# Moving the first batch's layer-0 FFN output load, residual add and layernorm statistics from the start of the second attention phase to the end of the first

A Trainium2 kernel in raw Bass, reviewed for correctness before it was run.

## The reference

~~~python
import numpy as np
import jax
import jax.numpy as jnp
def _softmax(x, axis=-1):
    return jax.nn.softmax(x, axis=axis)
def _gelu(x):
    return jax.nn.gelu(x, approximate=True)
def _silu(x):
    return jax.nn.silu(x)
def _sigmoid(x):
    return jax.nn.sigmoid(x)
def _layernorm(x, axis=-1, eps=1e-05):
    m = jnp.mean(x, axis=axis, keepdims=True)
    v = jnp.var(x, axis=axis, keepdims=True)
    return (x - m) / jnp.sqrt(v + eps)
def _scatter_add(tgt, idx, src, axis=0):
    return tgt.at[idx].add(src)
def _segment_sum(src, seg, n):
    return jax.ops.segment_sum(src, seg, n)
kernel_name = 'mk_adj_ffn_d2_adj_r2_04e87b'
def setup_inputs(seed: int=0):
    np.random.seed(seed)
    _w = jnp.asarray
    def _rec_inputs():
        import jax
        import jax.numpy as jnp
        _gk = jax.random.key(seed)
        x = -0.0005207 + 1.001 * jax.random.normal(jax.random.fold_in(_gk, 1), (8, 1024, 128), jnp.float32)
        _a = jax.random.bernoulli(jax.random.fold_in(_gk, 2), 0.0078125, (8, 1024, 1024))
        adj = _a.astype(jnp.int32)
        return (x, adj)
    x, adj = _rec_inputs()
    def _L0_gnn_setup():
        import jax, jax.numpy as jnp
        import numpy as np
        B, N, F = (4, 1024, 128)
        NEG = -9000000000000000.0
        key = jax.random.key(seed)
        k1, k2, k3, k4 = jax.random.split(key, 4)
        x = jax.random.normal(k1, (B, N, F), dtype=jnp.float32)
        adj = jax.random.randint(k2, (B, N, N), 0, 2, dtype=jnp.int32)
        W = jax.random.normal(k3, (F, F), dtype=jnp.float32) * 0.07
        a = jax.random.normal(k4, (2 * F, 1), dtype=jnp.float32) * 0.07
        return {'x': x, 'adj': adj, 'W': W, 'a': a}
    _L0_gnn_all = _L0_gnn_setup()
    _L0_gnn_in = {k: v for k, v in _L0_gnn_all.items() if k in ('W', 'a')}
    del _L0_gnn_all
    def _L0_ffn_setup():
        import jax, jax.numpy as jnp
        import numpy as np
        E = 8
        K = 2
        D = 128
        H = 256
        DOUT = 128
        EPS = 1e-05
        key = jax.random.key(seed)
        ks = jax.random.split(key, 9)
        s = 0.02
        return {'x': jax.random.normal(ks[0], (4, 4096, D), jnp.float32), 'gamma': 1.0 + 0.05 * jax.random.normal(ks[1], (D,), jnp.float32), 'beta': 0.05 * jax.random.normal(ks[2], (D,), jnp.float32), 'Wr': 0.01 * jax.random.normal(ks[3], (D, E), jnp.float32), 'br': jnp.zeros((E,), jnp.float32), 'W1': s * jax.random.normal(ks[4], (E, D, H), jnp.float32), 'b1': s * jax.random.normal(ks[5], (E, H), jnp.float32), 'W2': s * jax.random.normal(ks[6], (E, H, DOUT), jnp.float32), 'b2': s * jax.random.normal(ks[7], (E, DOUT), jnp.float32)}
    _L0_ffn_all = _L0_ffn_setup()
    _L0_ffn_in = {k: v for k, v in _L0_ffn_all.items() if k in ('gamma', 'beta', 'Wr', 'br', 'W1', 'b1', 'W2', 'b2')}
    del _L0_ffn_all
    def _L1_gnn_setup():
        import jax, jax.numpy as jnp
        import numpy as np
        B, N, D_IN, D_OUT, H = (8, 512, 128, 128, 8)
        HD = D_OUT // H
        ALPHA = 0.2
        key = jax.random.key(seed)
        k1, k2, k3, k4 = jax.random.split(key, 4)
        h = jax.random.normal(k1, (B, N, D_IN), dtype=jnp.float32)
        adj_mask = jax.random.randint(k2, (B, N, N), 0, 2, dtype=jnp.int64)
        idx = jnp.arange(N)
        adj_mask = adj_mask.at[:, idx, idx].set(1)
        lim_W = float(np.sqrt(6.0 / (D_IN + D_OUT)))
        W = jax.random.uniform(k3, (D_IN, D_OUT), minval=-lim_W, maxval=lim_W, dtype=jnp.float32)
        lim_a = float(np.sqrt(6.0 / (2 * HD + 1)))
        a = jax.random.uniform(k4, (2 * HD,), minval=-lim_a, maxval=lim_a, dtype=jnp.float32)
        return {'h': h, 'adj_mask': adj_mask, 'W': W, 'a': a}
    _L1_gnn_all = _L1_gnn_setup()
    _L1_gnn_in = {k: v for k, v in _L1_gnn_all.items() if k in ('W', 'a')}
    del _L1_gnn_all
    def _L1_ffn_setup():
        import jax, jax.numpy as jnp
        import numpy as np
        TOP_K = 2
        LN_EPS = 1e-05
        key = jax.random.key(seed)
        ks = jax.random.split(key, 8)
        B, S, D, E, H = (16, 512, 128, 8, 512)
        x = jax.random.normal(ks[0], (B, S, D), dtype=jnp.float32)
        Wr = jax.random.normal(ks[1], (D, E), dtype=jnp.float32) * 0.1
        br = jnp.zeros((E,), dtype=jnp.float32)
        ln_g = jnp.ones((E, D), dtype=jnp.float32)
        ln_b = jnp.zeros((E, D), dtype=jnp.float32)
        W1 = jax.random.normal(ks[2], (E, D, H), dtype=jnp.float32) * (1.0 / np.sqrt(D))
        b1 = jnp.zeros((E, H), dtype=jnp.float32)
        W2 = jax.random.normal(ks[3], (E, H, D), dtype=jnp.float32) * (1.0 / np.sqrt(H))
        b2 = jnp.zeros((E, D), dtype=jnp.float32)
        return {'x': x, 'Wr': Wr, 'br': br, 'ln_g': ln_g, 'ln_b': ln_b, 'W1': W1, 'b1': b1, 'W2': W2, 'b2': b2}
    _L1_ffn_all = _L1_ffn_setup()
    _L1_ffn_in = {k: v for k, v in _L1_ffn_all.items() if k in ('Wr', 'br', 'ln_g', 'ln_b', 'W1', 'b1', 'W2', 'b2')}
    del _L1_ffn_all
    return {'x': x, 'adj': adj, 'L0_gnn_W': _L0_gnn_in['W'], 'L0_gnn_a': _L0_gnn_in['a'], 'L0_ffn_gamma': _L0_ffn_in['gamma'], 'L0_ffn_beta': _L0_ffn_in['beta'], 'L0_ffn_Wr': _L0_ffn_in['Wr'], 'L0_ffn_br': _L0_ffn_in['br'], 'L0_ffn_W1': _L0_ffn_in['W1'], 'L0_ffn_b1': _L0_ffn_in['b1'], 'L0_ffn_W2': _L0_ffn_in['W2'], 'L0_ffn_b2': _L0_ffn_in['b2'], 'L1_gnn_W': _L1_gnn_in['W'], 'L1_gnn_a': _L1_gnn_in['a'], 'L1_ffn_Wr': _L1_ffn_in['Wr'], 'L1_ffn_br': _L1_ffn_in['br'], 'L1_ffn_ln_g': _L1_ffn_in['ln_g'], 'L1_ffn_ln_b': _L1_ffn_in['ln_b'], 'L1_ffn_W1': _L1_ffn_in['W1'], 'L1_ffn_b1': _L1_ffn_in['b1'], 'L1_ffn_W2': _L1_ffn_in['W2'], 'L1_ffn_b2': _L1_ffn_in['b2']}
def reference(x, adj, L0_gnn_W, L0_gnn_a, L0_ffn_gamma, L0_ffn_beta, L0_ffn_Wr, L0_ffn_br, L0_ffn_W1, L0_ffn_b1, L0_ffn_W2, L0_ffn_b2, L1_gnn_W, L1_gnn_a, L1_ffn_Wr, L1_ffn_br, L1_ffn_ln_g, L1_ffn_ln_b, L1_ffn_W1, L1_ffn_b1, L1_ffn_W2, L1_ffn_b2):
    import jax
    import jax.numpy as jnp
    def _L0_gnn_ref(x, adj, W, a):
        import jax, jax.numpy as jnp
        import numpy as np
        B, N, F = (4, 1024, 128)
        NEG = -9000000000000000.0
        h = jnp.einsum('bnf,fg->bng', x, W)
        f_src = h @ a[:F, 0]
        f_dst = h @ a[F:, 0]
        e = jax.nn.relu(f_src[:, :, None] + f_dst[:, None, :])
        att = jnp.where(adj > 0, e, NEG)
        att = jax.nn.softmax(att, axis=2)
        h_prime = jnp.einsum('bnm,bmf->bnf', att, h)
        return jax.nn.elu(h_prime)
    def _L0_ffn_ref(x, gamma, beta, Wr, br, W1, b1, W2, b2):
        import jax, jax.numpy as jnp
        import numpy as np
        E = 8
        K = 2
        D = 128
        H = 256
        DOUT = 128
        EPS = 1e-05
        mu = jnp.mean(x, axis=-1, keepdims=True)
        var = jnp.mean(jnp.square(x - mu), axis=-1, keepdims=True)
        xn = (x - mu) * jax.lax.rsqrt(var + EPS) * gamma + beta
        logits = jnp.einsum('bsd,de->bse', xn, Wr) + br
        top_vals, top_idx = jax.lax.top_k(logits, K)
        w = jax.nn.softmax(top_vals, axis=-1)
        w_full = jnp.einsum('bsk,bske->bse', w, jax.nn.one_hot(top_idx, E, dtype=w.dtype))
        y = jnp.zeros(x.shape[:-1] + (DOUT,), x.dtype)
        for e in range(E):
            h = jax.nn.gelu(jnp.einsum('bsd,dh->bsh', xn, W1[e]) + b1[e], approximate=False)
            y_e = jnp.einsum('bsh,hd->bsd', h, W2[e]) + b2[e]
            y = y + y_e * w_full[..., e, None]
        return y
    def _L1_gnn_ref(h, adj_mask, W, a):
        import jax, jax.numpy as jnp
        import numpy as np
        B, N, D_IN, D_OUT, H = (8, 512, 128, 128, 8)
        HD = D_OUT // H
        ALPHA = 0.2
        b, n, _ = h.shape
        Wh = (h @ W).reshape(b, n, H, HD).transpose(0, 2, 1, 3)
        a1, a2 = (a[:HD], a[HD:])
        e1 = jnp.einsum('bhnd,d->bhn', Wh, a1)
        e2 = jnp.einsum('bhnd,d->bhn', Wh, a2)
        e = e1[:, :, :, None] + e2[:, :, None, :]
        mask = adj_mask[:, None, :, :] == 0
        e = jnp.where(mask, -jnp.inf, e)
        e = jnp.where(e >= 0, e, ALPHA * e)
        attn = jax.nn.softmax(e, axis=-1)
        h_prime = jnp.einsum('bhij,bhjd->bhid', attn, Wh)
        return h_prime.transpose(0, 2, 1, 3).reshape(b, n, D_OUT)
    def _L1_ffn_ref(x, Wr, br, ln_g, ln_b, W1, b1, W2, b2):
        import jax, jax.numpy as jnp
        import numpy as np
        TOP_K = 2
        LN_EPS = 1e-05
        B, S, D = x.shape
        N = B * S
        xt = x.reshape(N, D)
        logits = xt @ Wr + br
        probs = jax.nn.softmax(logits, axis=-1)
        top_p, top_idx = jax.lax.top_k(probs, TOP_K)
        weights = top_p / top_p.sum(axis=-1, keepdims=True)
        mu = xt.mean(axis=-1, keepdims=True)
        var = ((xt - mu) ** 2).mean(axis=-1, keepdims=True)
        xn = (xt - mu) * jax.lax.rsqrt(var + LN_EPS)
        xe = xn[None, :, :] * ln_g[:, None, :] + ln_b[:, None, :]
        h = jax.nn.gelu(jnp.einsum('end,edh->enh', xe, W1) + b1[:, None, :], approximate=False)
        y = jnp.einsum('enh,ehd->end', h, W2) + b2[:, None, :]
        y_tok = jnp.transpose(y, (1, 0, 2))
        sel = jnp.take_along_axis(y_tok, top_idx[:, :, None], axis=1)
        out = (weights[:, :, None] * sel).sum(axis=1)
        return out.reshape(B, S, D)
    x = x + _L0_gnn_ref(_layernorm(x, axis=-1), adj, L0_gnn_W, L0_gnn_a)
    x = x + _L0_ffn_ref(_layernorm(x, axis=-1), L0_ffn_gamma, L0_ffn_beta, L0_ffn_Wr, L0_ffn_br, L0_ffn_W1, L0_ffn_b1, L0_ffn_W2, L0_ffn_b2)
    x = x + _L1_gnn_ref(_layernorm(x, axis=-1), adj, L1_gnn_W, L1_gnn_a)
    x = x + _L1_ffn_ref(_layernorm(x, axis=-1), L1_ffn_Wr, L1_ffn_br, L1_ffn_ln_g, L1_ffn_ln_b, L1_ffn_W1, L1_ffn_b1, L1_ffn_W2, L1_ffn_b2)
    return x
_drawn_inputs = setup_inputs
def setup_inputs(seed=0):
    import zlib
    import numpy as np
    out = dict(_drawn_inputs(seed))
    spreads = {'L0_ffn_br': (0.0, 0.1),
     'L1_ffn_br': (0.0, 0.1),
     'L1_ffn_ln_g': (1.0, 0.2),
     'L1_ffn_ln_b': (0.0, 0.1),
     'L1_ffn_b1': (0.0, 0.1),
     'L1_ffn_b2': (0.0, 0.1)}
    factors = {'L0_ffn_gamma': 4.993, 'L0_ffn_beta': 3.989, 'L0_ffn_b1': 3.936}
    for name, (base, spread) in spreads.items():
        noise = np.random.default_rng([zlib.crc32(name.encode()), seed]).standard_normal(out[name].shape)
        drawn = base * np.exp(spread * noise) if base else spread * noise
        out[name] = jnp.asarray(drawn.astype(out[name].dtype))
    for name, factor in factors.items():
        out[name] = (out[name] * factor).astype(out[name].dtype)
    return out
~~~

## The kernel before

This version passed the check below.

Parts that the change does not touch are left out, as marked.

~~~python
import concourse.bass as bass
from concourse import mybir
from contextlib import ExitStack
P = 128
B, N, D = 8, 1024, 128
NT = N // P
HALF = N // 2
EPS = 1e-5
FP32, FP32R, BF16 = mybir.dt.float32, mybir.dt.float32r, mybir.dt.bfloat16
FP8, I32, U32 = mybir.dt.float8e4, mybir.dt.int32, mybir.dt.uint32
ALU = mybir.AluOpType
ACT = mybir.ActivationFunctionType
AX = mybir.AxisListType
def wait(eng, s, v):
    if not isinstance(v, int) or v > 0:
        eng.wait_ge(s, v)
def hold(eng, *waits):
    for s, v in waits:
        wait(eng, s, v)
    eng.nop(nofuse=True)
RW = 144
TB = 256
TT = TB // P
NB = B * N * 2 // TB + 7
ES = B * N + TB
DUMMY = 8 * ES
ROWS = DUMMY + TB
SKIP = 1 << 20
E = 8
NR = 12
EXW = 256 // P + 2 + D
MOST = B * N // TB
XB, YB = 18, 12
PLACED = (5, 7, B)
BLOCKS = (32, 16, NB - 48)
BEGIN = (0, 32, 48)
# ... lines 37 to 40 left out
def router(nc, sb, sem, K, L, px, Wr, br, W1, b1, W2, b2, gamma, beta, RB, ex, padt, G, over, tb):
    last = L == 1
    H = W1.shape[2]
    HB = H // P
    EX = HB + 2 + D
    x_sb, ident, tab = K["x"], K["ident"], K["tab"]
    rows_d, pk_d = K["xs_dram"], K["pk_dram"][L]
    S = lambda n: sem(f"r{L}_{n}")
    T = lambda n, s, d: sb(f"r{L}_{n}", s, d)
# ... lines 50 to 156 left out
    def pool_scatter(pool, c, k, t0=0, t1=NT):
# ... lines 158 to 161 left out
        for t in range(t0, t1):
            pool.indirect_dma_start(rows_d, bass.IndirectOffsetOnAxis(ap=pos[:, c % 2, k, t:t + 1], axis=0),
                                    row[:, c % RB, k, t, :], None, bounds_check=ROWS - 1, oob_is_err=False).then_inc(s_sc[c % RB], 16)
    def dve_setup(dve):
        dve.memset(ohb[:, :, :], 0.0).then_inc(s_k, 1)
        dve.memset(row[:, :, :, :, D:RW], 0.0).then_inc(s_k, 1)
        dve.wait_ge(s_c, 11)
        dve.tensor_copy(iota[:, :], iotai[:, 0:E]).then_inc(s_k, 1)
# ... lines 170 to 172 left out
        dve.tensor_copy(ids[:, :, :], idi[:, :, :]).then_inc(s_k, 1)
        dve.tensor_scalar(run0[:, :], iotai[:, 0:E], float(ES), None, ALU.mult).then_inc(s_k, 1)
        dve.tensor_scalar(run[:, :], iotai[:, 0:E], float(ES), None, ALU.mult).then_inc(s_k, 1)
        if last:
            dve.wait_ge(s_w, 32)
            dve.tensor_copy(wrg[:, :], wr[:, :]).then_inc(s_wrg, 1)
        else:
            dve.wait_ge(s_w, 64)
            dve.tensor_scalar(wrg[:, :], wr[:, :], gam[:, :], None, ALU.mult).then_inc(s_wrg, 1)
            dve.tensor_copy(betw[:, :], bet[:, :].to_broadcast([P, P])).then_inc(s_bw, 1)
        dve.wait_ge(s_k, 9)
# ... lines 184 to 188 left out
    def dve_statistics(dve, c):
        xt = lambda t: x_sb[:, c * NT + t, :]
        for t in range(NT):
            ins = dve.bn_stats(stats[:, t, :], xt(t))
        ins.then_inc(s_st, 1)
        hold(dve, (s_st, c + 1), (s_nb, c))
        for t in range(NT):
# ... lines 196 to 198 left out
        wait(dve, s_rs, c)
        dve.tensor_scalar(pwi[:, 0, :], mv[:, :, 1], 1.0 + EPS, EPS * EPS, ALU.mult, ALU.add).then_inc(s_v, 1)
        dve.tensor_scalar(vr[:, 0, :], mv[:, :, 1], EPS, None, ALU.add).then_inc(s_v, 1)
        dve.wait_ge(s_v, 2 * c + 2)
        dve.reciprocal(vr[:, 1, :], vr[:, 0, :]).then_inc(s_vr, 1)
        dve.wait_ge(s_vr, c + 1)
        dve.tensor_tensor(pwi[:, 1, :], pwi[:, 0, :], vr[:, 1, :], ALU.mult).then_inc(s_pwi, 1)
    def dve_shift(dve, c):
        dve.wait_ge(s_rs, c + 1)
        wait(dve, s_xl, 2 * (c - 1))
        dve.scalar_tensor_tensor(nb[:, c % 2, :], mv[:, :, 0], -1.0, pwo[:, c % 2, 0, :], ALU.mult, ALU.mult).then_inc(s_nb, 1)
    def dve_choose(dve, c):
        r0 = c * NR
# ... lines 212 to 243 left out
    def dve_place(dve, c):
        q, v = c % RB, c % 2
        wait(dve, s_sc[q], 256 * (c // RB))
        if RB > 2:
            wait(dve, s_sc[(c + 1) % RB], 256 * ((c + 1) // RB))
        dve.tensor_copy(row[:, q, :, :, D].bitcast(I32), ids[:, :, :]).then_inc(s_meta, 1)
        dve.wait_ge(s_e, c + 1)
        dve.tensor_scalar(wgt[:, 2, :], wgt[:, 1, :], 1.0, None, ALU.add).then_inc(s_t, 1)
        dve.wait_ge(s_t, 5 * c + 1)
        dve.reciprocal(row[:, q, 0, :, D + 1], wgt[:, 2, :]).then_inc(s_meta, 1)
        dve.wait_ge(s_meta, 3 * c + 2)
        dve.tensor_tensor(row[:, q, 1, :, D + 1], wgt[:, 1, :], row[:, q, 0, :, D + 1], ALU.mult).then_inc(s_meta, 1)
        dve.tensor_scalar(ids[:, :, :], ids[:, :, :], float(2 * N), None, ALU.add).then_inc(s_t, 1)
        dve.wait_ge(s_pf, c + 1)
        dve.tensor_tensor(pall[:, :, :], pfs[:, 0:NT, :], run[:, :].unsqueeze(1).to_broadcast([P, NT, E]), ALU.add).then_inc(s_t, 1)
# ... lines 259 to 267 left out
    def dve_table(dve, n):
# ... lines 269 to 307 left out
        dve.tensor_scalar(tab[:, 1, i0:i0 + k], start, float(TB), float(DUMMY), ALU.mult, ALU.min).then_inc(s_tab, 1)
        if not most:
            dve.tensor_tensor(cbi[:, :], cbi[:, :], nbk[:, :], ALU.subtract).then_inc(s_u, 1)
            dve.wait_ge(s_u, 5 * n + 2)
# ... lines 312 to 317 left out
    def pe_setup(pe):
        if not last:
            pe.wait_ge(s_bw, 1)
            pe.matmul(px[1][:, 0:E], betw[:, :], wr[:, :], start=True, stop=True).then_inc(s_brp, 1)
        pe.wait_ge(s_wrg, 1)
        pe.wait_ge(s_c, 11)
    def pe_transpose(pe, c, g):
# ... lines 325 to 327 left out
        else:
            wait(pe, s_pf, c)
            if c == 0 and not last:
                pe.wait_ge(s_br, 1)
        for t in range(4):
            ins = pe.transpose(px[g][:, t * P:(t + 1) * P], row[:, c % RB, 0, g * 4 + t, 0:D], ident[:, :])
        ins.then_inc(s_xp0, 1)
    def pe_logits(pe, c):
# ... lines 336 to 345 left out
    def act_normalise(act, c):
# ... lines 347 to 349 left out
        for t in range(NT):
            ins = act.activation(row[:, q, 0, t, 0:D], x_sb[:, c * NT + t, :], ACT.Identity, scale=pwo[:, v, 0, t:t + 1], bias=nb[:, v, t:t + 1])
            if t % 4 == 3:
                ins.then_inc(s_xl, 1)
    def act_copy(act, c):
        q = c % RB
        act.wait_ge(s_xl, c * 2 + 2)
        act.activation(row[:, q, 1, :, 0:D], row[:, q, 0, :, 0:D], ACT.Copy).then_inc(s_dup, 1)
    def act_evacuate(act, c, g):
        act.wait_ge(s_xp0, c * 2 + g + 1)
# ... lines 360 to 373 left out
    R.act_normalise, R.act_copy, R.act_evacuate, R.act_logits, R.act_prefix = act_normalise, act_copy, act_evacuate, act_logits, act_prefix
    R.row = row
    R.s_k, R.s_br, R.s_lgr, R.s_exd, R.s_pf = s_k, s_br, s_lgr, s_exd, s_pf
    return R
def expert_blocks(nc, sem, K, L, layer, R, mem, banks, WB):
    H = layer[2].shape[2]
    HB = H // P
    EX = HB + 2 + D
    NM = NB * HB
    AHEAD, SKEW = 3, 3
    last = L == 1
    x_sb, ident, tab = K["x"], K["ident"], K["tab"]
    rows_d, y_d, pk_d = K["xs_dram"], K["y_dram"], K["pk_dram"][L]
    S = lambda n: sem(f"f{L}_{n}")
    Xb, wp, w1h, w1l, XTf, XTh, XTl, g, yt, ys = (mem[n] for n in "Xb wp w1h w1l XTf XTh XTl g yt ys".split())
    w1 = [w[:, 0:H] for w in wp]
    w2 = [w[:, H:H + HB * D].rearrange("p (k d) -> p k d", d=D) for w in wp]
    ex = [w[:, H + HB * D:H + HB * D + EX] for w in wp]
    yb = mem.get("yb")
    hps = [b[:, 0:TB] for b in banks[0:3]]
    ops = [b[:, 0:TT * D].rearrange("p (r d) -> p r d", d=D) for b in banks[3:5]]
    xps = banks[5][:, 0:TB]
    s_X = [S(f"X{i}") for i in range(XB)]
    s_W = [S(f"W{i}") for i in range(WB)]
    s_xp, s_XT, s_XTl, s_wh, s_wl = S("xp"), S("XT"), S("XTl"), S("wh"), S("wl")
    s_h, s_g, s_y, s_yt, s_ysc = S("h"), S("g"), S("y"), S("yt"), S("ysc")
    s_ys = [S(f"ys{i}") for i in range(YB)]
    s_yl = [S(f"yl{i}") for i in range(4)]
    s_add, s_o = S("add"), S("out")
    class F:
        pass
    def sp_load(sp, i):
        e = sp.value_load(tab[0:1, 0, i:i + 1], min_val=0, max_val=E - 1)
        first = sp.value_load(tab[0:1, 1, i:i + 1], min_val=0, max_val=DUMMY)
        if i >= XB:
            sp.wait_ge(s_ys[(i - XB) % YB], 16 * TT * ((i - XB) // YB + 1))
        sp.dma_start(Xb[:, i % XB, :, :], rows_d[bass.ds(first, TB), :].rearrange("(p r) w -> p r w", r=TT)).then_inc(s_X[i % XB], 16)
        if i >= WB:
            sp.wait_ge(s_yt, i - WB + 1)
        sp.dma_start(wp[i % WB], pk_d[bass.ds(e, 1), :, :].rearrange("o p w -> (o p) w")).then_inc(s_W[i % WB], 16)
    def sp_finish(sp):
        for i in range(YB):
            sp.wait_ge(s_ys[i], 16 * TT * len(range(i, NB, YB)))
        for b in range(B if last else 0):
            wait(sp, s_add, 2 * (b - 3))
            sp.dma_start(yb[:, b % 4, :, :, :], y_d[b * N:(b + 1) * N, :, :].rearrange("(p t) k d -> p t k d", t=NT)).then_inc(s_yl[b % 4], 16)
    def act_finish(act):
        for b in range(B):
            act.wait_ge(s_add, 2 * b + 2)
            act.dma_start(K["out"][:, b, :, :], x_sb[:, b * NT:(b + 1) * NT, :]).then_inc(s_o, 16)
        act.wait_ge(s_o, 16 * B)
    def pool_blocks(pool, between):
        for i in range(NB):
            pool.wait_ge(s_ysc, i + 1)
            for r in range(TT):
                pool.indirect_dma_start(y_d.rearrange("n k d -> (n k) d"), bass.IndirectOffsetOnAxis(ap=Xb[:, i % XB, r, D:D + 1].bitcast(U32), axis=0),
                                        ys[:, i % YB, r, :], None, bounds_check=2 * B * N - 1, oob_is_err=False).then_inc(s_ys[i % YB], 16)
            between(i)
    def dve_blocks(dve, between):
# ... lines 433 to 447 left out
        for i in range(AHEAD):
            split_w(i)
            split_x(i)
        for i in range(NB):
            if i + AHEAD < NB:
                split_x(i + AHEAD)
                split_w(i + AHEAD)
            if i:
                gate_block(i - 1)
            between(i)
        gate_block(NB - 1)
    def dve_finish(dve):
        for b in range(B if last else 0):
            dve.wait_ge(s_yl[b % 4], 16 * (b // 4 + 1))
            xb = x_sb[:, b * NT:(b + 1) * NT, :]
            dve.tensor_tensor(xb, xb, yb[:, b % 4, :, 0, :], ALU.add).then_inc(s_add, 1)
            dve.wait_ge(s_add, 2 * b + 1)
            dve.tensor_tensor(xb, xb, yb[:, b % 4, :, 1, :], ALU.add).then_inc(s_add, 1)
    def pe_blocks(pe, before, between):
        def transpose_block(i):
            pe.wait_ge(s_X[i % XB], 16 * (i // XB + 1))
            wait(pe, s_XT, 2 * i)
            for r in range(TT):
                ins = pe.transpose(xps[:, r * P:(r + 1) * P], Xb[:, i % XB, r, 0:D], ident[:, :])
            ins.then_inc(s_xp, 1)
# ... lines 473 to 502 left out
    def act_blocks(act, between):
# ... lines 504 to 518 left out
        for m in range(NM):
# ... lines 520 to 527 left out
            if k == HB - 1:
                between(i)
    F.sp_load, F.sp_finish, F.pool_blocks, F.dve_blocks, F.dve_finish = sp_load, sp_finish, pool_blocks, dve_blocks, dve_finish
    F.pe_blocks, F.act_blocks, F.act_finish = pe_blocks, act_blocks, act_finish
    return F
# ... lines 533 to 546 left out
def block_memory(early, late, rounded, H, WB):
    HB = H // P
# ... lines 549 to 563 left out
def phase_gat0(nc, sb, pb, sem, K, x_dram, adj, W, a, layer, matrices):
    x_sb, mask_dram = K["x"], K["mask_dram"]
    early, spare = sb("early", [P, 12288], FP32), sb("spare", [P, 2 * NT * N // 4], FP32)
    with nc.sbuf_tensor("late", [P, 2 * NT * HALF], FP32) as late:
# ... lines 568 to 575 left out
    V = sb("V", [P, 2, NT, D + 1], FP32)
    Pt, _ = place(late, 0, [2, NT, HALF])
    u = sb("u", [P, 2, N], FP32)
    stats = sb("stats", [P, NT, 6], FP32)
    mv = sb("mv", [P, NT, 2], FP32)
    rstd = sb("rstd", [P, NT, 1], FP32)
    powc = sb("powc", [P, NT, 1], FP32)
# ... lines 583 to 589 left out
    WT = sb("WT", [P, D], FP32)
# ... lines 591 to 604 left out
    HG = [(0, 3), (3, 3), (6, 2)]
    out = [pb(f"attout{i}", [P, 512], FP32) for i in range(3)]
    CE = D + 2
    WB = 8
    mem, _ = block_memory(early, rest, rounded, layer[2].shape[2], WB)
    mem["ys"], _ = place(spare, 0, [YB, TT, D])
    R = router(nc, sb, sem, K, 0, sbc, *layer, RB=2,
# ... lines 612 to 614 left out
    F = expert_blocks(nc, sem, K, 0, layer, R, mem, banks, WB)
# ... lines 616 to 634 left out
    LAST, END = B - 1, B
# ... lines 636 to 638 left out
    with nc.Block() as block:
        @block.sync
        def _(sp):
            def load(c):
                for t in range(NT):
                    wait(sp, s_clip, (c - 1) * NT + t + 1)
                    sp.dma_start(raw[:, t, :], adj_v[bass.ds(c, 1), t, :, :].rearrange("o p j -> (o p) j")).then_inc(s_raw[t], 16)
            sp.dma_start(x_sb[:, 0:NT, :], x_v[:, 0, :, :]).then_inc(s_x0, 16)
            sp.dma_start(Wext[:, 0:D], W).then_inc(s_w, 16)
            sp.dma_start(a2[:, 0:1], a[0:D, :]).then_inc(s_w, 16)
            sp.dma_start(a2[:, 1:2], a[D:2 * D, :]).then_inc(s_w, 16)
            load(0)
            sp.dma_start(x_sb[:, NT:B * NT, :].rearrange("p (b t) d -> p b t d", t=NT), x_v[:, 1:B, :, :]).then_inc(s_xr, 16)
            R.sp_setup(sp)
            def pack(L):
# ... lines 654 to 687 left out
        def _(pool):
# ... lines 689 to 692 left out
            def deviation(c):
                pool.wait_ge(s_var, c + 1)
                pool.tensor_tensor(rstd[:, :, :], mv[:, :, 1:2], powc[:, :, :], ALU.pow).then_inc(s_rstd, 1)
            def step(b, r, q, done, work, prepare):
                if b == -1:
# ... lines 698 to 738 left out
        def _(dve):
# ... lines 740 to 752 left out
            def moments(c):
                xt = lambda t: x_sb[:, bass.ds(c * NT + t, 1), :].rearrange("p o d -> p (o d)")
                for t in range(NT):
                    ins = dve.bn_stats(stats[:, t, :], xt(t))
                ins.then_inc(s_stat, 1)
                hold(dve, (s_stat, c + 1))
                for t in range(NT):
                    ins = dve.bn_aggr(mv[:, t, :], stats[:, t, :])
                ins.then_inc(s_m, 1)
                dve.wait_ge(s_m, c + 1)
                dve.tensor_scalar(mv[:, :, 1:2], mv[:, :, 1:2], EPS, None, ALU.add).then_inc(s_var, 1)
            def normalise(c):
                xt = lambda t: x_sb[:, bass.ds(c * NT + t, 1), :].rearrange("p o d -> p (o d)")
                dve.wait_ge(s_rstd, c + 1)
                wait(dve, s_xp, c * 2)
                for t in range(NT):
                    ins = dve.tensor_scalar(xl[:, t, :], xt(t), mv[:, t, 0:1], rstd[:, t, :], ALU.subtract, ALU.mult)
                    if t % 4 == 3:
                        ins.then_inc(s_xl, 1)
# ... lines 772 to 776 left out
            def largest(c):
                dve.wait_ge(s_V, c * 3 + 3)
                dve.reduce_max(dmax[:, 0:1], dcol[:, :], AX.X).then_inc(s_dm, 1)
                dve.wait_ge(s_dm, c + 1)
                dve.tensor_scalar(diag[:, :], ident[:, :], dmax[:, 0:1], None, ALU.mult).then_inc(s_dg, 1)
                wait(dve, s_hs, c)
                dve.reduce_sum(vsum[:, :], V[:, c % 2, :, 0:D].rearrange("p t d -> p d t"), AX.X).then_inc(s_vs, 1)
            def collect_largest(c):
                dve.wait_ge(s_mx, c + 1)
                dve.reduce_max(dmax[:, 1:2], misc[:, 2 * P:3 * P], AX.X).then_inc(s_dM, 1)
                dve.wait_ge(s_dM, c + 1)
                dve.tensor_scalar(ndmax[:, :], dmax[:, 1:2], -1.0, None, ALU.mult).then_inc(s_nd, 1)
            def finish(b, s, g):
                t0, n = HG[g]
                d = out[g][:, 0:n * (D + 1)].rearrange("p (t c) -> p t c", c=D + 1)[:, :, D]
                dve.wait_ge(s_out, b * NT + t0 + n)
                dve.tensor_scalar(lone[:, t0:t0 + n], d, 0.0, None, ALU.is_equal).then_inc(s_den, 1)
                dve.wait_ge(s_den, b * 6 + 2 * g + 1)
                dve.scalar_tensor_tensor(den[:, t0:t0 + n], lone[:, t0:t0 + n], float(N), d, ALU.mult, ALU.add).then_inc(s_den, 1)
# ... lines 796 to 799 left out
            def update(b, s):
# ... lines 801 to 806 left out
                dve.wait_ge(s_full, b + 1)
                dve.tensor_scalar(neg[:, :, :], att[:, s, :, :], 0.0, None, ALU.min).then_inc(s_neg, 1)
                xb = x_sb[:, bass.ds(b * NT, NT), :].rearrange("p t d -> p (t d)")
                dve.scalar_tensor_tensor(xb, att[:, s, :, :].rearrange("p t d -> p (t d)"), 0.0, xb, ALU.max, ALU.add).then_inc(s_up, 1)
            def update_negative(b):
                xb = x_sb[:, bass.ds(b * NT, NT), :].rearrange("p t d -> p (t d)")
                dve.wait_ge(s_e, b + 1)
                dve.wait_ge(s_up, b * 2 + 1)
# ... lines 815 to 885 left out
                if i == 7:
                    R.dve_place(dve, B - 2)
                if i == 8:
                    R.dve_table(dve, 1)
                if i == 12:
                    R.dve_choose(dve, B - 1)
                if i == 16:
                    R.dve_place(dve, B - 1)
                if i == 17:
                    R.dve_table(dve, 2)
            hold(dve, (s_out, B * NT))
            F.dve_blocks(dve, between)
        @block.tensor
        def _(pe):
            pe.wait_ge(s_w, 48)
            pe.transpose(misc[:, 0:P], Wext[:, 0:D], ident[:, :]).then_inc(s_wt, 1)
            pe.wait_ge(s_dv, 1)
            pe.matmul(out[0][:, 0:2], WT[:, :], a2[:, :], start=True, stop=True).then_inc(s_wt, 1)
            pe.wait_ge(s_dv, 3)
            pe.wait_ge(s_setup, 3)
            def attend(b, s, t):
                pe.wait_ge(s_Pt[t // 4], b + 1)
                g = t // 3
                wait(pe, s_att, (b - 1) * NT + sum(HG[g]))
                c0 = (t - HG[g][0]) * (D + 1)
# ... lines 911 to 1116 left out
def phase_gat1(nc, sb, pb, sem, K, W, a, layer):
    NH, HD, ALPHA = 8, D // 8, 0.2
    C = HD + 1
    ONE = 0x38383838
    STEEP = 1e20
    BY_DVE = (2, 2, 2, 1) * (NH // 4)
    E2, E1R = slice(0, NH), slice(32, 32 + NH)
    x_sb, ident = K["x"], K["ident"]
    mask_dram = K["mask_dram"]
    S = lambda n: sem(f"g1_{n}")
    T = lambda n, s, d: sb(f"g1_{n}", s, d)
    early = T("early", [P, 11712], FP32)
    with nc.sbuf_tensor("g1_late", [P, 14528], FP32) as late:
        pass
    rounded, rest = reuse(sb, 14528, layer[2].shape[2])
    mask, G = [None, None], [None, None]
    mask[0], n = place(early, 0, [NT, N], FP8)
    G[0], n = place(early, n, [NT, NH, 3, 2 * C], BF16)
    g32, n = place(early, n, [NT, NH, 2 * C])
    xT, n = place(early, n, [2, N])
    xl, n = place(early, n, [NT, D])
    hV, n = place(early, n, [NT, D + 2 * NH])
    near, n = place(late, 0, [3, NT, N], FP8)
    mask[1], n = place(late, n, [NT, N], FP8)
    G[1], n = place(late, n, [NT, NH, 3, 2 * C], BF16)
    s_row, n = place(late, n, [3, N])
    e1T = T("e1T", [32 + NH, N], FP32)
    rows_dram = K["rows_dram"]
    stats = T("stats", [P, NT, 6], FP32)
    mv = T("mv", [P, B * NT, 2], FP32)
    rstd = T("rstd", [P, B * NT], FP32)
    powc = T("powc", [P, NT], FP32)
    y_d = K["y_dram"]
    Wext = T("Wext", [P, D + 2 * NH], FP32)
    ab = T("ab", [P, 2 * HD], FP32)
    We = T("We", [P, 32 + NH], FP32)
    ones8 = T("ones8", [NH, P], FP32)
    largest2 = T("largest2", [NH, 1], FP32)
    diag2 = T("diag2", [NH, NH], FP32)
    nd = T("nd", [P, 2, NT, NH], FP32)
    steep = T("steep", [P, 2, NT, NH], FP32)
    dmax = T("dmax", [P, NH], FP32)
    zz = T("zz", [P, 4, NT, NH], FP32)
    wtmp = zz[:, :, :, :].rearrange("p k t h -> p (k t h)").rearrange("p (k d) -> p k d", d=D)
    FF = T("FF", [P, 2, NT, NH], FP32)
    EE = T("EE", [P, 2, 2, NT, NH], FP32)
    parts = T("parts", [P, 2 * 3 * NT * NH * C], FP32)
    Af, Bf, n = [None, None], [None, None], 0
    for s in range(2):
        Af[s], n = place(parts, n, [NT, NH, C])
# ... lines 1167 to 1174 left out
    HG = [(0, 3), (3, 3), (6, 2)]
    CE = D + 2 * NH
    MX = e1_ps[:, 0, 0:NH]
    EX = layer[2].shape[2] // P + 2 + D
    WB, SOON = 8, 5
# ... lines 1180 to 1185 left out
    R = router(nc, sb, sem, K, 1, [e1_ps[:, 0, :], e1_ps[:, 1, :]], *layer, RB=2,
               ex=place(early, NT * N // 4, [E, EX])[0], padt=mem["padt"], G=mem["G"], over=mem["over"], tb=mem["tb"])
    yb, _ = place(R.row[:, :, :, :, :].rearrange("p q k t w -> p (q k t w)"), 0, [2, NT, 2, D])
    banks = [bp[0][:, 0, :], bp[0][:, 1, :], ap[:, :], bp[1][:, 0, :], bp[1][:, 1, :], misc[:, :]]
    F = expert_blocks(nc, sem, K, 1, layer, R, mem, banks, WB)
    s_c, s_w, s_ws, s_mask = S("c"), S("w"), S("ws"), S("mask")
    s_add, s_st, s_m, s_var, s_rstd, s_xl, s_xp, s_xT, s_hp, s_hV = (S(n) for n in "add st m var rstd xl xp xT hp hV".split())
    s_yl = [S(f"yl{i}") for i in range(2)]
    s_lo, s_dg, s_mx, s_dM, s_nd, s_zf, s_zd, s_z, s_F, s_E, s_we = (S(n) for n in "lo dg mx dM nd zf zd z F E we".split())
    s_gv, s_g32, s_hi, s_rem, s_mid, s_G = (S(n) for n in "gv g32 hi rem mid G".split())
    s_row_ready = [S(f"row{i}") for i in range(3)]
    s_e1p, s_e1, s_e1st, s_cmp, s_cmpA, s_near, s_bp, s_Bf, s_ap, s_Af = (S(n) for n in "e1p e1 e1st cmp cmpA near bp Bf ap Af".split())
    s_prod, s_sum, s_rden, s_on, s_x = (S(n) for n in "prod sum rden on x".split())
    E1, LARGEST, BROADCAST, EVAC_E1 = 1, 4, 5, 7
    NORM, TRANSPOSE, EVAC_XT, PROJECT, EVAC_H, STEEPNESS, EXPONENTS, FACTORS, SCALED, HIGH, MIDDLE, REMAINDER, LOW = \
# ... lines 1201 to 1218 left out
    def add(eng, b):
# ... lines 1220 to 1222 left out
        eng.wait_ge(s_on, b + 1)
        xb = x_sb[:, b * NT:(b + 1) * NT, :].rearrange("p t (h d) -> p t h d", d=HD)
        eng.tensor_tensor(xb, xb, onx, ALU.add).then_inc(s_x, 1)
    def steps(step):
        for b in range(-1, B + 1):
            ordinary = b < B - 1
            step(b, b - 2 if ordinary else -1, b - 3 if b < B else -1, 1 <= b <= B, 0 <= b < B, b <= B - 2)
    LAST, END = B - 1, B
    def ends(b):
        return b == B
    def more(b):
        return b < B - 2
    with nc.Block() as block:
        @block.sync
        def _(sp):
            def load_outputs(b):
                wait(sp, s_add, 2 * (b - 1))
                sp.dma_start(yb[:, b % 2, :, :, :], y_d[b * N:(b + 1) * N, :, :].rearrange("(p t) k d -> p t k d", t=NT)).then_inc(s_yl[b % 2], 16)
            load_outputs(0)
            sp.dma_start(Wext[:, 0:D], W).then_inc(s_w, 16)
            sp.dma_start(ab[:, :], a.rearrange("(o e) -> o e", o=1).to_broadcast([P, 2 * HD])).then_inc(s_w, 16)
            load_outputs(1)
            R.sp_setup(sp)
            def load_row(b, h):
                k = b * NH + h
                if h == 0:
                    sp.wait_ge(s_e1st, (b + 1) * 16)
                wait(sp, s_cmp, k - 2)
                wait(sp, s_cmpA, k - 2)
                sp.dma_start(s_row[:, k % 3, :], rows_dram[bass.ds(b, 1), h, :].to_broadcast([P, N])).then_inc(s_row_ready[k % 3], 16)
            def step(b, r, q, done, work, prepare):
                s = b % 2
                if work:
                    for h in range(4):
                        if b == 0 and h == 1:
                            load_outputs(5)
                            load_outputs(6)
                        load_row(b, h)
                if prepare:
# ... lines 1262 to 1266 left out
                if b == -1:
                    load_outputs(2)
                    load_outputs(3)
                    R.sp_params(sp)
                    load_outputs(4)
                if work:
                    for h in range(4, NH):
                        if b == 0 and h == 5:
                            load_outputs(7)
                        load_row(b, h)
                if prepare:
# ... lines 1278 to 1289 left out
                if i == BEGIN[2]:
                    R.sp_padded(sp)
                if i == SOON:
                    hold(sp, (s_ap, B * NH), (s_bp, B * NH))
                F.sp_load(sp, i)
            F.sp_finish(sp)
        @block.gpsimd
        def _(pool):
            pool.memset(ones8[:, :], 1.0).then_inc(s_c, 1)
            pool.memset(powc[:, :], -0.5).then_inc(s_c, 1)
            pool.wait_ge(s_c, 2)
            def deviation(c):
                pool.wait_ge(s_var, c + 1)
                pool.tensor_tensor(rstd[:, c * NT:(c + 1) * NT], mv[:, c * NT:(c + 1) * NT, 1], powc[:, :], ALU.pow).then_inc(s_rstd, 1)
            def step(b, r, q, done, work, prepare):
                s = b % 2
                if b == -1:
                    deviation(0)
                    R.pool_setup(pool)
                    for c in range(1, B):
                        deviation(c)
                if 0 <= r < B:
                    R.pool_roots(pool, r)
                if b == LAST:
                    R.pool_roots(pool, B - 3)
                if q >= 0:
                    R.pool_gate(pool, q)
                if done and not ends(b):
                    combine(pool, b - 1, 1 - s)
                if done and not ends(b):
                    add(pool, b - 1)
                if q >= 0:
# ... lines 1322 to 1346 left out
        def _(dve):
            dve.wait_ge(s_w, 32)
            for k in range(2):
                dve.tensor_tensor(wtmp[:, k, :].rearrange("p (h d) -> p h d", d=HD), Wext[:, 0:D].rearrange("p (h d) -> p h d", d=HD),
                                  ab[:, k * HD:(k + 1) * HD].unsqueeze(1).to_broadcast([P, NH, HD]), ALU.mult).then_inc(s_ws, 1)
            dve.wait_ge(s_ws, 2)
            for k in range(2):
                dve.reduce_sum(Wext[:, D + k * NH:D + (k + 1) * NH], wtmp[:, k, :].rearrange("p (h d) -> p h d", d=HD), AX.X).then_inc(s_ws, 1)
            dve.memset(We[:, :], 0.0).then_inc(s_we, 1)
            dve.wait_ge(s_ws, 4)
            dve.wait_ge(s_we, 1)
            dve.tensor_copy(We[:, E2], Wext[:, D + NH:CE]).then_inc(s_we, 1)
            dve.tensor_copy(We[:, E1R], Wext[:, D:D + NH]).then_inc(s_we, 1)
            def add_outputs(c):
                xb = x_sb[:, c * NT:(c + 1) * NT, :]
                dve.wait_ge(s_yl[c % 2], 16 * (c // 2 + 1))
                dve.tensor_tensor(xb, xb, yb[:, c % 2, :, 0, :], ALU.add).then_inc(s_add, 1)
                dve.wait_ge(s_add, 2 * c + 1)
                dve.tensor_tensor(xb, xb, yb[:, c % 2, :, 1, :], ALU.add).then_inc(s_add, 1)
                dve.wait_ge(s_add, 2 * c + 2)
                for t in range(NT):
                    ins = dve.bn_stats(stats[:, t, :], x_sb[:, c * NT + t, :])
                ins.then_inc(s_st, 1)
                dve.wait_ge(s_st, c + 1)
                for t in range(NT):
                    ins = dve.bn_aggr(mv[:, c * NT + t, :], stats[:, t, :])
                ins.then_inc(s_m, 1)
                dve.wait_ge(s_m, c + 1)
                dve.tensor_scalar(mv[:, c * NT:(c + 1) * NT, 1], mv[:, c * NT:(c + 1) * NT, 1], EPS, None, ALU.add).then_inc(s_var, 1)
            def normalise_at(c, n):
                xt = lambda t: x_sb[:, bass.ds(c * NT + t, 1), :].rearrange("p o d -> p (o d)")
                if n == NORM:
                    dve.wait_ge(s_rstd, c + 1)
                    wait(dve, s_xp, c * 2)
                    for t in range(NT):
                        ins = dve.tensor_scalar(xl[:, t, :], xt(t), mv[:, c * NT + t, 0:1], rstd[:, c * NT + t:c * NT + t + 1], ALU.subtract, ALU.mult)
                        if t % 4 == 3:
                            ins.then_inc(s_xl, 1)
            def prepare_at(c, f, n):
                e1, e2 = hV[:, :, D:D + NH], hV[:, :, D + NH:CE]
# ... lines 1387 to 1391 left out
                if n == LARGEST:
# ... lines 1393 to 1395 left out
                    wait(dve, s_mx, c)
                    dve.tensor_scalar(diag2[:, :], ident[E2, E2], largest2[:, :], None, ALU.mult).then_inc(s_dg, 1)
                if n == STEEPNESS:
                    dve.wait_ge(s_mx, c + 1)
                    dve.tensor_copy(dmax[:, :], MX).then_inc(s_dM, 1)
                    dve.wait_ge(s_hV, c * 3 + 3)
                    dve.tensor_scalar(nd[:, f, :, :], e2, -1.0, None, ALU.mult).then_inc(s_nd, 1)
                    dve.tensor_scalar(steep[:, f, :, :], e2, STEEP, None, ALU.mult).then_inc(s_nd, 1)
                if n == EXPONENTS:
                    dve.wait_ge(s_dM, c + 1)
# ... lines 1406 to 1410 left out
                    dve.wait_ge(s_zd, c * 3 + 1)
                    dve.tensor_scalar(zz[:, 2, :, :], zz[:, 1, :, :], ALPHA, None, ALU.mult).then_inc(s_zd, 1)
                    dve.wait_ge(s_zd, c * 3 + 2)
                    dve.tensor_tensor(zz[:, 3, :, :], zz[:, 1, :, :], zz[:, 2, :, :], ALU.max).then_inc(s_zd, 1)
# ... lines 1415 to 1435 left out
            def compare(b, s, h):
# ... lines 1437 to 1439 left out
                for j in range(BY_DVE[h]):
                    ins = dve.tensor_scalar(near[:, k % 3, j, :], s_row[:, k % 3, :], nd[:, s, j, h:h + 1], None, ALU.is_ge, saturate=False)
                ins.then_inc(s_cmp, 1)
            def keep_neighbours(b, s, h):
# ... lines 1444 to 1448 left out
                nu = near[:, k % 3, :, :].bitcast(U32)
                dve.tensor_tensor(nu, nu, mask[s].bitcast(U32), ALU.bitwise_and).then_inc(s_near, 1)
            def sum_parts(b, s, h):
                k = b * NH + h
                dve.wait_ge(s_bp, k + 1)
                dve.reduce_sum(Bf[s][:, :, h, :].rearrange("p (g t) c -> p g t c", g=2),
                               bp[h % 2][:, :, 0:4 * 6 * C].rearrange("p g (t s c) -> p g t c s", s=3, c=2 * C), AX.X).then_inc(s_Bf, 2)
                dve.wait_ge(s_ap, k + 1)
                dve.tensor_copy(Af[s][:, h, :, :], ap[:, 0:NH * C].rearrange("p (h c) -> p h c", c=C)).then_inc(s_Af, 1)
            def step(b, r, q, done, work, prepare):
                s = b % 2
                if b == -1:
                    add_outputs(0)
                    add_outputs(1)
                    normalise_at(0, NORM)
                if b == 1:
                    dve.wait_ge(s_add, 2 * B)
                    R.dve_setup(dve)
                if b == END:
                    sum_parts(b - 1, 1 - s, NH - 1)
                for h in range(NH if b < END else 0):
                    if work:
                        compare(b, s, h)
                    if b == -1 and h < 3:
                        add_outputs(h + 2)
                    if prepare:
                        prepare_at(b + 1, 1 - s, 2 * h)
                    if work:
                        keep_neighbours(b, s, h)
                        if h:
                            sum_parts(b, s, h - 1)
                    if b == 0 and h in (1, 3, 5):
                        add_outputs(5 + h // 2)
                    if h == 0 and done:
                        sum_parts(b - 1, 1 - s, NH - 1)
# ... lines 1484 to 1513 left out
                    if more(b):
                        normalise_at(b + 2, 2 * h)
                        normalise_at(b + 2, 2 * h + 1)
            steps(step)
            def between(i):
# ... lines 1519 to 1544 left out
            F.dve_blocks(dve, between)
            F.dve_finish(dve)
        @block.tensor
        def _(pe):
# ... lines 1549 to 1764 left out
def build(nc, A, out, stop=9):
    outer = ExitStack()
    with outer:
        sem = lambda n: outer.enter_context(nc.semaphore(n))
        keep = lambda n, s, d: outer.enter_context(nc.sbuf_tensor(n, s, d))
        K = dict(x=keep("x_sb", [P, B * NT, D], FP32), mask_dram=nc.dram_tensor("mask_dram", (B, P, NT, N // 4), I32, kind="Internal").ap(),
                 ident=keep("ident", [P, P], FP32), identb=keep("identb", [P, P], BF16), lift=keep("lift", [P, 1], FP32))
        K["rows_dram"] = nc.dram_tensor("rows_dram", (B, 8, N), FP32, kind="Internal").ap()
        K["xs_dram"] = nc.dram_tensor("xs_dram", (ROWS, RW), FP32, kind="Internal").ap()
        K["y_dram"] = nc.dram_tensor("y_dram", (B * N, 2, D), FP32, kind="Internal").ap()
        K["pk_dram"] = [nc.dram_tensor(f"pk{L}_dram", (E, P, 2 * H + H // P + 2 + D), FP32, kind="Internal").ap() for L, H in ((0, 256), (1, 512))]
        K["tab"] = keep("tab", [P, 2, NB], I32)
        K["out"] = out.rearrange("b (p t) d -> p b t d", t=NT)
        K["rmax"] = bass.bass_isa.ReduceOp.max
        s_c = sem("consts")
        with nc.Block() as block:
            @block.gpsimd
            def _(pool):
                pool.memset(K["ident"][:, :], 0.0).then_inc(s_c, 1)
                pool.memset(K["identb"][:, :], 0.0).then_inc(s_c, 1)
                pool.memset(K["lift"][:, :], 40.0).then_inc(s_c, 1)
                pool.wait_ge(s_c, 3)
                for m in (K["ident"], K["identb"]):
                    pool.affine_select(out=m[:, :], in_=m[:, :], compare_op=ALU.not_equal, fill=1.0,
                                       base=0, pattern=[[-1, P]], channel_multiplier=1).then_inc(s_c, 1)
                pool.wait_ge(s_c, 5)
        def phase(f, *args):
            with ExitStack() as ctx:
                sb = lambda n, s, d: ctx.enter_context(nc.sbuf_tensor(n, s, d))
                pb = lambda n, s, d: ctx.enter_context(nc.psum_tensor(n, s, d))
                own = []
                def own_sem(n):
                    own.append(nc.alloc_semaphore(name=n))
# ... lines 1798 to 1804 left out
def kernel(**inputs):
# ... lines 1806 to 1811 left out
    for name in inputs:
        v = _np.ascontiguousarray(inputs[name])
        arrays[f"in_{name}"] = v
        args[name] = nc.dram_tensor(f"in_{name}", v.shape, _mybir.dt.from_np(v.dtype), kind="ExternalInput").ap()
    out = nc.dram_tensor("out_0", (8, 1024, 128), _mybir.dt.float32, kind="ExternalOutput").ap()
# ... lines 1817 to 1820 left out
~~~

## The change

The second attention phase used to begin by loading batch 0's two routed FFN outputs, adding them into `x_sb` and computing layernorm moments before anything could be normalised. The change does this work at the tail of the first phase, straight after the last expert block. The idle router row buffer serves as the landing area, and `y_stats` and `y_mv` are kept across phases. The second phase can then normalise batch 0 at once, while SP starts with batch 1. The semaphore counts of `s_add`, `s_st`, `s_m`, `s_var` and `s_yl[0]` there are shifted down by one batch.

~~~diff
--- before.py
+++ after.py
@@ -398,8 +398,9 @@
     s_xp, s_XT, s_XTl, s_wh, s_wl = S("xp"), S("XT"), S("XTl"), S("wh"), S("wl")
     s_h, s_g, s_y, s_yt, s_ysc = S("h"), S("g"), S("y"), S("yt"), S("ysc")
     s_ys = [S(f"ys{i}") for i in range(YB)]
     s_yl = [S(f"yl{i}") for i in range(4)]
+    y_first, _ = place(R.row[:, :, :, :, :].rearrange("p q k t w -> p (q k t w)"), 0, [NT, 2, D])
     s_add, s_o = S("add"), S("out")
     class F:
         pass
     def sp_load(sp, i):
@@ -413,8 +414,10 @@
         sp.dma_start(wp[i % WB], pk_d[bass.ds(e, 1), :, :].rearrange("o p w -> (o p) w")).then_inc(s_W[i % WB], 16)
     def sp_finish(sp):
         for i in range(YB):
             sp.wait_ge(s_ys[i], 16 * TT * len(range(i, NB, YB)))
+        if not last:
+            sp.dma_start(y_first, y_d[0:N, :, :].rearrange("(p t) k d -> p t k d", t=NT)).then_inc(s_yl[0], 16)
         for b in range(B if last else 0):
             wait(sp, s_add, 2 * (b - 3))
             sp.dma_start(yb[:, b % 4, :, :, :], y_d[b * N:(b + 1) * N, :, :].rearrange("(p t) k d -> p t k d", t=NT)).then_inc(s_yl[b % 4], 16)
     def act_finish(act):
@@ -456,8 +459,24 @@
                 gate_block(i - 1)
             between(i)
         gate_block(NB - 1)
     def dve_finish(dve):
+        if not last:
+            x0, stats, mv = x_sb[:, 0:NT, :], K["y_stats"], K["y_mv"]
+            dve.wait_ge(s_yl[0], 16)
+            dve.tensor_tensor(x0, x0, y_first[:, :, 0, :], ALU.add).then_inc(s_add, 1)
+            dve.wait_ge(s_add, 1)
+            dve.tensor_tensor(x0, x0, y_first[:, :, 1, :], ALU.add).then_inc(s_add, 1)
+            dve.wait_ge(s_add, 2)
+            for t in range(NT):
+                ins = dve.bn_stats(stats[:, t, :], x_sb[:, t, :])
+            ins.then_inc(s_add, 1)
+            dve.wait_ge(s_add, 3)
+            for t in range(NT):
+                ins = dve.bn_aggr(mv[:, t, :], stats[:, t, :])
+            ins.then_inc(s_add, 1)
+            dve.wait_ge(s_add, 4)
+            dve.tensor_scalar(mv[:, 0:NT, 1], mv[:, 0:NT, 1], EPS, None, ALU.add).then_inc(s_add, 1)
         for b in range(B if last else 0):
             dve.wait_ge(s_yl[b % 4], 16 * (b // 4 + 1))
             xb = x_sb[:, b * NT:(b + 1) * NT, :]
             dve.tensor_tensor(xb, xb, yb[:, b % 4, :, 0, :], ALU.add).then_inc(s_add, 1)
@@ -894,8 +913,9 @@
                 if i == 17:
                     R.dve_table(dve, 2)
             hold(dve, (s_out, B * NT))
             F.dve_blocks(dve, between)
+            F.dve_finish(dve)
         @block.tensor
         def _(pe):
             pe.wait_ge(s_w, 48)
             pe.transpose(misc[:, 0:P], Wext[:, 0:D], ident[:, :]).then_inc(s_wt, 1)
@@ -1141,10 +1161,9 @@
     G[1], n = place(late, n, [NT, NH, 3, 2 * C], BF16)
     s_row, n = place(late, n, [3, N])
     e1T = T("e1T", [32 + NH, N], FP32)
     rows_dram = K["rows_dram"]
-    stats = T("stats", [P, NT, 6], FP32)
-    mv = T("mv", [P, B * NT, 2], FP32)
+    stats, mv = K["y_stats"], K["y_mv"]
     rstd = T("rstd", [P, B * NT], FP32)
     powc = T("powc", [P, NT], FP32)
     y_d = K["y_dram"]
     Wext = T("Wext", [P, D + 2 * NH], FP32)
@@ -1235,11 +1254,10 @@
     with nc.Block() as block:
         @block.sync
         def _(sp):
             def load_outputs(b):
-                wait(sp, s_add, 2 * (b - 1))
+                wait(sp, s_add, 2 * (b - 2))
                 sp.dma_start(yb[:, b % 2, :, :, :], y_d[b * N:(b + 1) * N, :, :].rearrange("(p t) k d -> p t k d", t=NT)).then_inc(s_yl[b % 2], 16)
-            load_outputs(0)
             sp.dma_start(Wext[:, 0:D], W).then_inc(s_w, 16)
             sp.dma_start(ab[:, :], a.rearrange("(o e) -> o e", o=1).to_broadcast([P, 2 * HD])).then_inc(s_w, 16)
             load_outputs(1)
             R.sp_setup(sp)
@@ -1298,9 +1316,9 @@
             pool.memset(ones8[:, :], 1.0).then_inc(s_c, 1)
             pool.memset(powc[:, :], -0.5).then_inc(s_c, 1)
             pool.wait_ge(s_c, 2)
             def deviation(c):
-                pool.wait_ge(s_var, c + 1)
+                wait(pool, s_var, c)
                 pool.tensor_tensor(rstd[:, c * NT:(c + 1) * NT], mv[:, c * NT:(c + 1) * NT, 1], powc[:, :], ALU.pow).then_inc(s_rstd, 1)
             def step(b, r, q, done, work, prepare):
                 s = b % 2
                 if b == -1:
@@ -1358,21 +1376,21 @@
             dve.tensor_copy(We[:, E2], Wext[:, D + NH:CE]).then_inc(s_we, 1)
             dve.tensor_copy(We[:, E1R], Wext[:, D:D + NH]).then_inc(s_we, 1)
             def add_outputs(c):
                 xb = x_sb[:, c * NT:(c + 1) * NT, :]
-                dve.wait_ge(s_yl[c % 2], 16 * (c // 2 + 1))
+                dve.wait_ge(s_yl[c % 2], 16 * ((c + 1) // 2))
                 dve.tensor_tensor(xb, xb, yb[:, c % 2, :, 0, :], ALU.add).then_inc(s_add, 1)
-                dve.wait_ge(s_add, 2 * c + 1)
+                dve.wait_ge(s_add, 2 * c - 1)
                 dve.tensor_tensor(xb, xb, yb[:, c % 2, :, 1, :], ALU.add).then_inc(s_add, 1)
-                dve.wait_ge(s_add, 2 * c + 2)
+                dve.wait_ge(s_add, 2 * c)
                 for t in range(NT):
                     ins = dve.bn_stats(stats[:, t, :], x_sb[:, c * NT + t, :])
                 ins.then_inc(s_st, 1)
-                dve.wait_ge(s_st, c + 1)
+                dve.wait_ge(s_st, c)
                 for t in range(NT):
                     ins = dve.bn_aggr(mv[:, c * NT + t, :], stats[:, t, :])
                 ins.then_inc(s_m, 1)
-                dve.wait_ge(s_m, c + 1)
+                dve.wait_ge(s_m, c)
                 dve.tensor_scalar(mv[:, c * NT:(c + 1) * NT, 1], mv[:, c * NT:(c + 1) * NT, 1], EPS, None, ALU.add).then_inc(s_var, 1)
             def normalise_at(c, n):
                 xt = lambda t: x_sb[:, bass.ds(c * NT + t, 1), :].rearrange("p o d -> p (o d)")
                 if n == NORM:
@@ -1457,13 +1475,12 @@
                 dve.tensor_copy(Af[s][:, h, :, :], ap[:, 0:NH * C].rearrange("p (h c) -> p h c", c=C)).then_inc(s_Af, 1)
             def step(b, r, q, done, work, prepare):
                 s = b % 2
                 if b == -1:
-                    add_outputs(0)
+                    normalise_at(0, NORM)
                     add_outputs(1)
-                    normalise_at(0, NORM)
                 if b == 1:
-                    dve.wait_ge(s_add, 2 * B)
+                    dve.wait_ge(s_add, 2 * B - 2)
                     R.dve_setup(dve)
                 if b == END:
                     sum_parts(b - 1, 1 - s, NH - 1)
                 for h in range(NH if b < END else 0):
@@ -1773,8 +1790,10 @@
         K["xs_dram"] = nc.dram_tensor("xs_dram", (ROWS, RW), FP32, kind="Internal").ap()
         K["y_dram"] = nc.dram_tensor("y_dram", (B * N, 2, D), FP32, kind="Internal").ap()
         K["pk_dram"] = [nc.dram_tensor(f"pk{L}_dram", (E, P, 2 * H + H // P + 2 + D), FP32, kind="Internal").ap() for L, H in ((0, 256), (1, 512))]
         K["tab"] = keep("tab", [P, 2, NB], I32)
+        K["y_stats"] = keep("y_stats", [P, NT, 6], FP32)
+        K["y_mv"] = keep("y_mv", [P, B * NT, 2], FP32)
         K["out"] = out.rearrange("b (p t) d -> p b t d", t=NT)
         K["rmax"] = bass.bass_isa.ReduceOp.max
         s_c = sem("consts")
         with nc.Block() as block:
~~~

## The check

The check is the build for the chip, then a run in the instruction-level simulator with its race detector on. The run must end, and the outputs must be finite and agree with the reference within bounds. The ways it can end:

A. it passes
B. a data race: two accesses to the same memory (SBUF, PSUM or DRAM) that nothing orders, a PSUM bank conflict among them
C. a semaphore race: a wait that different increments can meet, or an increment or clear that is not ordered with a wait and can change what the wait sees
D. deadlock or hang: instructions wait on each other for ever, whether the build finds the cycle, the simulator stops, or the run times out
E. NaN or inf turns up in an output or on the way
F. wrong values: finite, but they differ from the reference by more than the check allows
G. a read of memory that was never written or still holds another tile's data, or an access out of bounds
H. the build refuses the kernel: no space, an operand or instruction that the hardware rules do not allow, or a check of the builder such as low-precision accumulation
I. the chip stops the program with an error

## The review, before the run

**Landing buffer `y_first` in phase 0.** It takes 8·2·128 = 2048 floats of `R.row`, which holds 2·2·8·144 = 4608.
- Earlier readers of `row` are PE transposes, ACT copy, DVE place and Pool's scatters. Earlier writers are ACT normalise/copy and DVE setup and place.
- PE, ACT and DVE accesses lead through logits, positions and `s_meta` into the scatter.
- SP must have waited for every scatter before loading blocks from 48 on, since it reads `xs_dram` there. Those lines are hidden, but the earlier version needed them.
- The new `dma_start` sits behind all the `s_ys` waits in `sp_finish`, so every scatter into `y_d` has landed. `dve.wait_ge(s_yl[0], 16)` then guards the read. Safe, provided phase 0 calls `F.sp_finish`, which it needs anyway for `y_d`.

**`x_sb` batch 0.** ACT's normalise read of it precedes DVE's choose and place through the logits chain, so the late in-place add is ordered.

**New DVE chain.** `s_add` goes 1, 2, 3, 4, with a wait before each dependent step: add, add, `bn_stats`, `bn_aggr`, add EPS. The fifth increment has no waiter.

**Phase 1 counts, with batches 1 to 7 only.**
- `s_add` is 2c after `add_outputs(c)`. The waits `2 * c - 1` and `2 * c` match.
- `s_yl[1]` receives b = 1, 3, 5, 7 (16 to 64). `s_yl[0]` receives b = 2, 4, 6 (16 to 48). `16 * ((c + 1) // 2)` gives 16, 16, 32, 32, 48, 48, 64 for c = 1 to 7. Correct.
- Slot reuse: load b waits for `2 * (b - 2)`, which is `add_outputs(b - 2)`, the last reader of that slot. Loads 1 and 2 need no wait because both slots are fresh. Two loads on one semaphore are never in flight together.
- `s_st`, `s_m` and `s_var` reach c after batch c, and the waits use c.
- `dve.wait_ge(s_add, 2 * B - 2)` is 14 = 7·2. It still protects `yb`, which aliases `row`, from `dve_setup`. Batches 5, 6 and 7 are added at b = 0, before it.

**Deadlock.** DVE now runs `normalise_at(0, NORM)` first and waits for `s_rstd` ≥ 1. Pool's `deviation(0)` depends only on its own memsets, because `wait(pool, s_var, 0)` emits nothing. Load 3 needs `add_outputs(1)`, which needs load 1, issued near the start. Load 5 needs `s_add` ≥ 6, which is batch 3, reached in step −1. No cycle.

**Statistics buffers.** In phase 1 `stats` is rewritten only after the `s_m` wait. Phase 0's `bn_aggr` finished under `s_add` ≥ 4. Pool reads `mv` columns 0–7 while DVE writes columns from 8 on, so they are disjoint.

**Space.** The kept tensors add 192 + 512 = 704 bytes per partition in phase 0 and nothing net in phase 1. The visible phase 0 buffers (`x_sb` 32 KiB, `early` 48, `spare` 16, `late` 32, `V` and `u` about 16, `row` 18) leave room, though some allocations are hidden.

**Numerics and layout.** The formulas, the rearrange and the order of additions are as before.

**Least trusted place.** The final `tensor_scalar(mv[:, 0:NT, 1], ..., EPS, ...)` is followed by no wait. Pool reads that slice first thing in phase 1, also without one. Only the end of `nc.Block()` and the phase boundary order the two, and they must also order the last `s_add` increment against the clearing of phase semaphores. The constants block does end in an explicit `pool.wait_ge(s_c, 5)`. If the boundary drains every engine, this is sound. A boundary made only of sequencer semaphore operations would leave a race on `mv`, since the Trainium skill's PSUM page says such operations do not signal completion. A drain with an all-engine barrier is the likelier implementation. A hidden wait still using the old `s_add` total of 16 would hang, but the visible uses were all shifted consistently.

A 0.77, B 0.09, C 0.04, D 0.04, E 0.005, F 0.02, G 0.01, H 0.02, I 0.005

Forecast: A

## The result

The version passed the check.

## An earlier try

An earlier version of this change read memory that it had not written, or went out of bounds:

~~~text
RuntimeError: Attempt to read data for sbuf tensor y_mv (id: 12) accessed memory that's uninitialized
~~~

From that version to this one:

~~~diff
--- before.py
+++ after.py
@@ -908,18 +908,19 @@
                     R.dve_table(dve, 1)
                 if i == 12:
                     R.dve_choose(dve, B - 1)
                 if i == 16:
                     R.dve_place(dve, B - 1)
                 if i == 17:
                     R.dve_table(dve, 2)
             hold(dve, (s_out, B * NT))
             F.dve_blocks(dve, between)
+            F.dve_finish(dve)
         @block.tensor
         def _(pe):
             pe.wait_ge(s_w, 48)
             pe.transpose(misc[:, 0:P], Wext[:, 0:D], ident[:, :]).then_inc(s_wt, 1)
             pe.wait_ge(s_dv, 1)
             pe.matmul(out[0][:, 0:2], WT[:, :], a2[:, :], start=True, stop=True).then_inc(s_wt, 1)
             pe.wait_ge(s_dv, 3)
             pe.wait_ge(s_setup, 3)
             def attend(b, s, t):
~~~

## Which parts matter

Each of these was run through the same check:

- the change without its part at lines 460 to 898 (from `for b in range(B if last else 0):`) of the kernel before: read memory that it had not written, or went out of bounds ("RuntimeError: Attempt to read data for sbuf tensor y_mv (id: 12) accessed memory that's uninitialized")
- the change without its part at lines 1302 to 1366 (from `pool.wait_ge(s_var, c + 1)`) of the kernel before: deadlocked ("DeadlockException: Deadlock detected! / simulate(): machine quiescent with 44 timeline(s) still parked — deadlock: /   core 0 I-11625: parked on SemWait { wait: SyncWait { sync_type: semaphore, id: 198, ant_name: Some("g1_add"), wait_mode: sem_ge_imm, wait_value: Some(2), wait_reg: None }, receive_overhead_ns: 0 }")
- the change without its part at lines 1370 to 1374 (from `dve.wait_ge(s_st, c + 1)`) of the kernel before: deadlocked ("DeadlockException: Deadlock detected! / simulate(): machine quiescent with 49 timeline(s) still parked — deadlock: /   core 0 I-11629: parked on SemWait { wait: SyncWait { sync_type: semaphore, id: 198, ant_name: Some("g1_add"), wait_mode: sem_ge_imm, wait_value: Some(4), wait_reg: None }, receive_overhead_ns: 0 }")

## Why

The pass rests on three things: who produces batch 0's moments, how the phase 1 counts were moved, and what orders the two phases.

**Producer of the moments.** `deviation(0)` on Pool reads `mv[:, 0:NT, 1]`. `wait(pool, s_var, c)` emits nothing for c = 0, because `wait` skips a zero value. The only writer of those columns is the new branch in `dve_finish`, reached through `F.dve_finish(dve)` after `F.dve_blocks(dve, between)` in phase 0. The earlier try had the branch and the load but no call. It stopped with "sbuf tensor y_mv (id: 12) accessed memory that's uninitialized". Leaving out both branch and call gave the same error. By the visible code, Pool's `deviation(0)` is the read that fails. Batch 0 would also have lacked its FFN residual.

**Counts.** Phase 1's `g1_add` is a different semaphore from the `f0_add` raised in `dve_finish`, so it counts batches 1 to 7 and ends at 14. After `add_outputs(c)` it stands at 2c.

In the second run with a part left out, `deviation` again waits for `s_var` ≥ c + 1, and the `s_yl` and `s_add` waits of `add_outputs` are the old ones.
- On DVE, `normalise_at(0, NORM)` stands before `add_outputs(1)`, which makes the first `s_var` increment.
- On Pool, the wait for `s_var` ≥ 1 stands before the `pow` that raises `s_rstd`.
- So DVE waits for `s_rstd` and Pool waits for `s_var`, each for the other.
- The printed waiter, `g1_add` at 2, matches `load_outputs(3)` on SP (2·(3 − 2)) by its value in the visible code. It is a consequence, not the cause.
- Even without that cycle, `add_outputs(1)` would wait for `s_add` ≥ 3 after its own first increment.

In the third run `add_outputs(1)` raises `s_st` to 1, and the next line on the same engine waits for 2. The waiter and the only holder of further increments are both DVE. The printed wait, `g1_add` at 4, matches `load_outputs(4)`, which needs the `add_outputs(2)` that DVE never reaches.

**Slot reuse in `yb`.** `wait(sp, s_add, 2 * (b - 2))` means that `add_outputs(b - 2)`, the last reader of that slot, is done. The tight trip is b = 6.
- On SP, `load_outputs(6)` stands before `load_row(0, 1)`.
- On DVE, `compare(0, s, 1)` stands before `add_outputs(5)`.
- The new wait is 8, met by `add_outputs(4)` in step −1.
- The old `2 * (b - 1)` would ask for 10, which is `add_outputs(5)`. DVE would wait for a row behind SP's wait, if `compare` waits for its row in the lines left out (not run).

Likewise `dve.wait_ge(s_add, 2 * B)` left at 16 could never be met with a total of 14 (not run).

**Landing buffer.** `y_first` covers the first 2048 floats of phase 0's `R.row`. Its load follows every `s_ys` wait in `sp_finish`, so all of `y_d` has landed. DVE reads it behind `dve.wait_ge(s_yl[0], 16)`. The order against the router's last scatters from `row` passes through lines left out; the race detector found nothing there.

**Phase boundary.** No semaphore in the visible code orders the EPS addition in `dve_finish` before `deviation(0)`. The end of the phase does so as far as the race detector can tell. The pass does not show by which mechanism.

## On a chip

The EPS addition at the end of phase 0 and Pool's read at the start of phase 1 are ordered only by the phase boundary, part of whose code is left out above. The Trainium skill's PSUM page says that an increment on a sequencer-only instruction does not signal completion while one on a drain does, so a chip run depends on what that boundary emits; nothing shown settles it.

## The review in hindsight

The forecast was right. What decided it was counting `s_add` as 2c over batches 1 to 7 and matching each shifted wait to it, together with the remark that `wait(pool, s_var, 0)` emits nothing, which breaks the cycle between DVE and Pool. The runs with parts left out agree with this: undoing the `s_var`, `s_yl` and `s_add` waits together deadlocks, and so does undoing the `s_st` and `s_m` waits. No run undid the `s_var` wait or the `s_add` waits alone.

It also named the phase boundary as the least trusted place and gave B 0.09. The race detector reported nothing, although the boundary's code remains out of view.

One real gap lies in the deadlock paragraph. It worked loads 3 and 5 and then wrote "No cycle." The tightest load is 6, since SP issues it ahead of `load_row(0, 1)` while DVE reaches `add_outputs(5)` only after `compare(0, s, 1)`. Load 6 needs `s_add` ≥ 8, met in step −1, and load 7 needs 10, met at h = 1 of step 0. Both hold, but the review did not show it.

It did not single out the call `F.dve_finish(dve)` as the line on which the initialised `y_mv` depends. The earlier try failed for want of exactly that call.

## What to carry to other kernels

When the first trip of a loop moves to an earlier phase, recount every wait on every semaphore that the trip used to raise, including slot-reuse waits and final totals. In the runs above, restoring one group of old counts led to a deadlock. Check that the moved code is called and not only defined, because its consumer may no longer have a wait that would expose a missing producer. In a deadlock report, look past the printed waiter for the engine that waits on its own later increment or on an engine that waits for it.
